# A change to a kernel

A Trainium2 kernel in raw Bass. Each change is traced through the code before it is run; then its result is given, and at the end why.

## The inputs

From the reference program:

~~~python
kernel_name = 'mk_macaron_d1_jaxref_r8_d4d0e9'
~~~

The reference program's inputs, by name, type and shape:

~~~text
L0_attn_hidden_states: float32 [2, 1024, 128]
L0_attn_mu_x: float32 [128]
L0_attn_W_x1: float32 [160, 128]
L0_attn_W_x2: float32 [128, 160]
L0_attn_x_bias: float32 [5, 128]
L0_attn_W_r: float32 [64, 128]
L0_attn_W_k: float32 [64, 128]
L0_attn_W_v: float32 [128, 128]
L0_attn_W_g: float32 [128, 128]
L0_attn_A_w: float32 [64, 128]
L0_attn_B_w: float32 [64, 64]
L0_attn_b_w: float32 [64]
L0_attn_bonus: float32 [4, 16]
L0_attn_gn_weight: float32 [128]
L0_attn_gn_bias: float32 [128]
L0_attn_W_o: float32 [128, 128]
L0_ffn_router_w: float32 [8, 128]
L0_ffn_w1: float32 [8, 512, 128]
L0_ffn_b1: float32 [8, 512]
L0_ffn_w2: float32 [8, 128, 512]
L0_ffn_b2: float32 [8, 128]
~~~

## The kernel

This version passes the check below. Parts that the changes do not touch are left out, as marked.

~~~python
from contextlib import ExitStack
import concourse.bass as bass
from concourse import mybir
ALU = mybir.AluOpType
ACT = mybir.ActivationFunctionType
AX = mybir.AxisListType
F32 = mybir.dt.float32
F32R = mybir.dt.float32r
P = 128
NB = 2
NT = 512
E, FC = 8, 4
BLOCKS = 8
SLOTS = E * FC
ALL = BLOCKS * SLOTS
KD, NH, NV = 16, 4, 32
NS, VG = 2, 16
RH = NS * NH
UNITS = 2 * NB
EPS = 1e-5
PREP = [None, 6, 34, 77, 119, 129, 172, 216]
UNIT = [37, 79, 121, 165]
PAUSE = (0, 0, 2, 2)
LAG = 3
EQ = 2
NQ = E // EQ
HS, QS, SS = 5, 8, 4
FP, PS, GS, VS = 3, 3, 6, 5
VD = 2
T_DEV, T_NRM, T_CHN, T_LO = 1, 2, 4, 5
T_LG, T_EXP, T_RT = 6, 7, 8
T_XM, T_Z, T_MUS, T_PR, T_SC = 5, 7, 9, 12, 18
T_HOLD, SC = T_PR + 3, 20
T_PO = T_SC + SC + 2
T_VAR, T_OUT = T_PO + 2, T_PO + 8
MIX = (1, 0, 2, 3, 4)
MUS_BANK, STATE_BANK = (0, 1, 2, 0, 1), (1, 2, 0)
C_ID, C_RED, C_CEN, C_AVG, C_BET, C_TIE = 0, 128, 256, 384, 512, 640
C_ALL = C_TIE + 64
W_X1, W_X2, W_X2B, W_R, W_K, W_A, W_B = 0, 160, 288, 416, 544, 672, 800
W_V, W_G, W_O = 928, 1056, 1184
W_RT = W_O + P
W_B1, W_B2 = W_RT + E, W_RT + E + E * FC
W_MU, W_XB = W_B2 + E, W_B2 + E + 1
W_BW, W_U, W_GW, W_GB = W_XB + 5, W_XB + 6, W_XB + 7, W_XB + 8
W_ALL = W_GB + 1
def step_of(i, n):
    t = n - UNIT[i]
    return t if t < T_HOLD else max(t - PAUSE[i], T_HOLD)
def slot_of(i, t):
    return UNIT[i] + t + (PAUSE[i] if t > T_HOLD else 0)
def gates_slot(k, c):
    if k == 0 and c < GS // EQ:
        return -1
    return max(4 * (k * E + (c + 1) * EQ - GS) + 4, PREP[k] + T_RT + 3 if k else 0)
def scan_at(t):
    j = t - T_SC
    return 4 * (j // 5) + j % 5 if 0 <= j < SC and j % 5 < 4 else None
def layernorms():
    starts = sorted([(PREP[k], 0, k) for k in range(1, BLOCKS)] + [(UNIT[i], 1, i) for i in range(UNITS)])
    place = {(kind, j): 1 + n for n, (_, kind, j) in enumerate(starts)}
    place[0, 0] = 0
    return [place[0, k] for k in range(BLOCKS)], [place[1, i] for i in range(UNITS)]
LN_FFN, LN_ATT = layernorms()
ROUTED = [1 + sum(PREP[k] + T_LG < slot_of(i, T_SC) for k in range(1, BLOCKS)) for i in range(UNITS)]
SCANNED = [0] + [sum(slot_of(i, T_SC) < PREP[k] for i in range(UNITS)) for k in range(1, BLOCKS)]
def home(k):
    return k // NB % 2, k % NB
def combine_slot(g):
    return 4 * g + {0: 10}.get(g, 7)
def in_parts(n):
    scans = any(slot_of(i, T_SC) - 3 <= n < slot_of(i, T_OUT) for i in range(UNITS))
    return n >= SLOTS and n % FC < FP and not scans
def parts_to(n):
    return sum(in_parts(k) for k in range(n))
PARTS = [n for n in range(ALL) if in_parts(n)]
def program(nc, xT_in, wexp_in, small_in, const_in, gate_dram, v_dram, out):
    with ExitStack() as ctx:
        def sb(name, shape, dt=F32):
            return ctx.enter_context(nc.sbuf_tensor(name, shape, dt))
        def sem(name):
            return ctx.enter_context(nc.semaphore(name))
        xT = sb("xT", [P, 2, NB, NT])
        pool_a = sb("pool_a", [P, 10 * NT])
        w1raw = pool_a[:, 0:E * NT].rearrange("p (e n) -> p e n", e=E)
        u = pool_a[:, 0:5 * NT].rearrange("p (i n) -> p i n", i=5)
        w1hi = sb("w1hi", [P, E, FC, P], F32R)
        w1lo = sb("w1lo", [P, E, FC, P], F32R)
        w2 = sb("w2", [P, E, FC, P])
# ... lines 90 to 93 left out
        mv = sb("mv", [P, 8, 2])
        bst = sb("bst", [P, 8, 6])
        std = sb("std", [P, 8])
        half = sb("half", [P, 1])
        rstd = sb("rstd", [P, 8])
        shift = sb("shift", [P, 8])
        xnt = sb("xnt", [P, 8, P])
# ... lines 101 to 106 left out
        w2hi = sb("w2hi", [P, E, FP, P], F32R)
        w2lo = sb("w2lo", [P, E, FP, P], F32R)
        G = sb("G", [P, GS, NT])
# ... lines 110 to 112 left out
        gy = sb("gy", [P, 2, NT])
# ... lines 114 to 123 left out
        S = pool_a[:, 5 * NT:5 * NT + SS * (NT + 1)].rearrange("p (a n) -> p a n", a=SS)
# ... lines 125 to 129 left out
        U = [ctx.enter_context(nc.psum_tensor(f"U{i}", [P, NT], F32)) for i in range(2)]
        Y = [ctx.enter_context(nc.psum_tensor(f"Y{i}", [P, NT], F32)) for i in range(2)]
        A = [ctx.enter_context(nc.psum_tensor(f"A{i}", [P, NT], F32)) for i in range(4)]
        ident = const[:, C_ID:C_ID + P]
        tie4 = const[:, C_TIE:C_TIE + 4 * E].rearrange("p (t e) -> p t e", e=E)
        def w(at, n, rows=slice(0, P)):
            return small[rows, at:at + n]
        x_in = [sem(f"x_in{k}") for k in range(UNITS)]
        w1_in, w2_in = [sem(f"w1_in{e}") for e in range(E)], [sem(f"w2_in{e}") for e in range(E)]
        vec_l, small_l, id_l, const_l = sem("vec_in"), sem("small_in"), sem("id_in"), sem("const_in")
        v_out, v_in = [sem(f"v_out{i}") for i in range(UNITS)], [sem(f"v_in{k}") for k in range(VS)]
        g_out = [sem(f"g_out{k}") for k in range(BLOCKS)]
        g_in = [sem(f"g_in{k}") for k in range(GS // EQ)]
        w1hi_s, w1lo_s, rw_r, out_done = sem("w1hi_s"), sem("w1lo_s"), sem("rw_r"), sem("out_done")
        ln_src, ln_mv, ln_var, ln_rsd, ln_rst, ln_nrm, ln_T = (sem(n) for n in ("ln_src", "ln_mv", "ln_var", "ln_rsd", "ln_rst", "ln_nrm", "ln_T"))
        xn_hi, xn_lo, xa_rdy = sem("xn_hi"), sem("xn_lo"), sem("xa_rdy")
        lg, lg_sub, p_exp, g_row, warm = sem("logits"), sem("logits_sub"), sem("p_exp"), sem("gate_rows_r"), sem("warm")
        half_s, hv_r, hr_r, hx_r, hr_p = (sem(n) for n in ("half_s", "hv_r", "hr_r", "hx_r", "hr_p"))
        up, h_f, h_lo, down = sem("up"), sem("h_f"), sem("h_lo"), sem("down")
        w2hi_s, w2lo_s = sem("w2hi_s"), sem("w2lo_s")
        comb, acc = sem("comb"), sem("acc")
        dch, pch = sem("dve_chain"), sem("carry_r")
        xa_zero, xa_prev, xm_r, z_p, z_r, mus, mterm, u_r = (sem(n) for n in ("xa_zero", "xa_prev", "xm_r", "z_p", "z_r", "mus", "mterm", "u_r"))
        pr, aw_r, q_r, k_r, quk_r, bet, bet_c, bv_r = (sem(n) for n in ("proj", "aw_r", "q_r", "k_r", "quk_r", "beta", "beta_c", "bv_r"))
        v_r, sg_t, sg_r, wb_r, e_r, dec_r = (sem(n) for n in ("v_r", "sg_t", "sg_r", "wb_r", "e_r", "dec_r"))
        vp, kv_r, st_r, qs_r, red, o_r, seed, s_zero = (sem(n) for n in ("vp", "kv_r", "st_r", "qs_r", "red", "o_r", "seed", "s_zero"))
        cen, sq_r, var_p, ysc_r, yoff_r, yo_r, yp, x_att = (sem(n) for n in ("cen", "sq_r", "var_p", "ysc_r", "yoff_r", "yo_r", "yp", "x_att"))
        block = ctx.enter_context(nc.Block())
        @block.sync
        def _(sp):
# ... lines 160 to 162 left out
            def rows_in(k):
                h, b = home(k)
                sp.dma_start(xT[:, h, b, :], xi[:, h, b]).then_inc(x_in[k], 16)
            def weights(e):
                sp.dma_start(w1raw[:, e, :], wi[:, e, 0]).then_inc(w1_in[e], 16)
                sp.dma_start(w2[:, e].rearrange("p f n -> p (f n)"), wi[:, e, 1]).then_inc(w2_in[e], 16)
            def gates_to_rows(k):
                b = k % NB
                sp.wait_ge(g_row, k + 1)
                for q4 in range(4):
                    sp.dma_start(gate_dram[k // NB][b * 32:b * 32 + 32, q4 * 32:q4 * 32 + 32],
                                 gate_T[q4 * 32:q4 * 32 + 32, b, :]).then_inc(g_out[k], 16)
            def gates_in(k, c):
                at = (k * E + c * EQ) % GS
                sp.wait_ge(g_out[k], 64)
                if k * E + (c + 1) * EQ > GS:
                    sp.wait_ge(comb, k * E + (c + 1) * EQ - GS)
                rows = gate_dram[k // NB].rearrange("(b k e t) p -> b k (e t p)", b=NB, k=NQ, e=EQ)
                sp.dma_start(G[:, at:at + EQ, :].rearrange("p e n -> p (e n)"),
                             rows[k % NB, c].partition_broadcast(P)).then_inc(g_in[at // EQ], 16)
            def values(i):
                sp.wait_ge(v_r, i + 1)
                for d in range(VD):
                    sp.dma_start(v_dram[i].rearrange("(r d) n -> r d n", d=VD)[:, d, :], v[:, :]).then_inc(v_out[i], 16)
                sp.wait_ge(v_out[i], 16 * VD)
                for m in range(VS):
                    n = i * VG + m
                    if n >= VS:
                        sp.wait_ge(vp, n - VS + 1)
                    sp.dma_start(vb[:, n % VS, :], value_rows(v_dram[i], m)).then_inc(v_in[n % VS], 16)
            def rows_out(k):
                h, b = home(k)
                sp.wait_ge(acc, (k + 1) * E)
                sp.dma_start(ov[:, h, b], xT[:, h, b, :]).then_inc(out_done, 16)
            rows_in(0)
            sp.dma_start(ident, const_in[:, C_ID:C_ID + P]).then_inc(id_l, 16)
            sp.dma_start(w(W_RT, W_ALL - W_RT), small_in[:, W_RT:W_ALL]).then_inc(vec_l, 16)
            weights(0)
            weights(1)
            sp.dma_start(const[:, C_ID + P:C_ALL], const_in[:, C_ID + P:C_ALL]).then_inc(const_l, 16)
            rows_in(1)
            for e in range(2, 4):
                weights(e)
            gates_to_rows(0)
            for c in range(GS // EQ):
                gates_in(0, c)
            for e in range(4, E):
                weights(e)
            rows_in(2)
            sp.dma_start(w(0, W_RT), small_in[:, 0:W_RT]).then_inc(small_l, 16)
            rows_in(3)
            for n in range(ALL):
                for i in range(UNITS):
                    if n == UNIT[i] + T_PR + 1:
                        values(i)
                for k in range(1, BLOCKS):
                    if n == PREP[k] + T_RT + 3:
                        gates_to_rows(k)
                for k in range(BLOCKS):
                    for c in range(NQ):
                        if n == gates_slot(k, c):
                            gates_in(k, c)
                for k in (4, 5):
                    if n == (k + 1) * SLOTS + 8:
                        rows_out(k)
            for k in (6, 7):
                rows_out(k)
            sp.wait_ge(out_done, 64)
        @block.tensor
        def _(pe):
            mm = pe.matmul
            def ffn_up(n):
                k, e, f = n // SLOTS, n // FC % E, n % FC
                if n >= 2:
                    pe.wait_ge(h_f, n - 1)
                if f == 0 and e == 0:
                    pe.wait_ge(xn_hi, k + 1)
                    pe.wait_ge(xn_lo, k + 1)
                if k == 0 and f == 0:
                    pe.wait_ge(w1hi_s, e + 1)
                    pe.wait_ge(w1lo_s, e + 1)
                dst = U[n % 2][:, :]
                mm(dst, w1lo[:, e, f, :], xhi[:, k % NB, :], start=True, stop=False)
                mm(dst, w1hi[:, e, f, :], xlo[:, k % NB, :], start=False, stop=False)
                mm(dst, w1hi[:, e, f, :], xhi[:, k % NB, :], start=False, stop=True).then_inc(up, 1)
            def ffn_down(n):
                g, f = n // FC, n % FC
                if g < E and f == 0:
                    pe.wait_ge(w2_in[g], 16)
                if f == 0 and g >= 2:
                    pe.wait_ge(comb, g - 1)
                dst, first, final = Y[g % 2][:, :], f == 0, f == FC - 1
                if in_parts(n):
                    at = PARTS.index(n) % PS
                    if g < 2 * E:
                        pe.wait_ge(w2lo_s, g % E + 1)
                    pe.wait_ge(h_lo, parts_to(n + 1))
                    mm(dst, w2lo[:, g % E, f, :], hid_hi[:, at, :], start=first, stop=False)
                    mm(dst, w2hi[:, g % E, f, :], hid_lo[:, at, :], start=False, stop=False)
                    mm(dst, w2hi[:, g % E, f, :], hid_hi[:, at, :], start=False, stop=final).then_inc(down, 1)
                else:
                    pe.wait_ge(h_f, n + 1)
                    mm(dst, w2[:, g % E, f, :], hid[:, n % HS, :], start=first, stop=final).then_inc(down, 1)
            def keep_clock(n):
                for _ in range(n):
                    mm(Y[1][:, :], hid[:, HS - 1, 0:P], hid[:, HS - 1, :], start=True, stop=True)
            def to_tokens(bank, k):
                half, b = home(k)
                for t in range(4):
                    last = pe.transpose(bank[:, t * P:(t + 1) * P], xT[:, half, b, t * P:(t + 1) * P], ident)
                last.then_inc(ln_src, 1)
            def to_channels(ln, bank):
                pe.wait_ge(ln_nrm, ln + 1)
                for t in range(4):
                    last = pe.transpose(bank[:, t * P:(t + 1) * P], xnt[:, ln % 2 * 4 + t, :], ident)
                last.then_inc(ln_T, 1)
            def logits(k):
                pe.wait_ge(xn_hi, k + 1)
                pe.wait_ge(xn_lo, k + 1)
                if k == 0:
                    pe.wait_ge(rw_r, 1)
                for t in range(4):
                    dst = A[3][:, t * 2 * E:(t + 1) * 2 * E]
                    for x in (xlo, xhi):
                        last = mm(dst, x[:, k % NB, t * P:(t + 1) * P], rwh[:, :, :].rearrange("p k e -> p (k e)"),
                                  start=(x is xlo), stop=(x is xhi))
                last.then_inc(lg, 1)
            def prepare(k, t):
                if t == 0:
                    if k < UNITS:
                        pe.wait_ge(x_in[k], 16)
                    else:
                        pe.wait_ge(x_att, k - UNITS + 1)
                    pe.wait_ge(lg_sub, k)
                    if SCANNED[k]:
                        pe.wait_ge(o_r, SCANNED[k])
                    to_tokens(A[3], k)
                if t == T_CHN:
                    to_channels(LN_FFN[k], A[3])
                if t == T_LG:
                    logits(k)
# ... lines 304 to 316 left out
            def proj(i, bank, at, c):
                mm(A[bank][:, :], w(at, P), u[:, c, :], start=True, stop=True).then_inc(pr, 1)
            def reduce(i, n):
                pe.wait_ge(qs_r, i * VG + 4 * n + 4)
                if n == 0:
                    pe.wait_ge(lg_sub, ROUTED[i])
                c0 = C_RED + 32 * n
                for c in range(4):
                    last = mm(A[3][32 * c:32 * c + 32, :], const[:, c0:c0 + 32], qs[:, (4 * n + c) % QS, :],
                              start=(n == 0), stop=(n == 3))
                last.then_inc(red, 1)
            def attend(i, t):
# ... lines 329 to 358 left out
                if t == T_PR + 1:
                    pe.wait_ge(aw_r, i + 1)
                    mm(A[0][:, :], w(W_B, P, slice(0, 64)), aw[0:64, :], start=True, stop=True).then_inc(wb_r, 1)
                    pe.wait_ge(q_r, i + 1)
                    pe.wait_ge(u_r, 5 * i + 4)
# ... lines 364 to 375 left out
                if t == T_VAR:
                    pe.wait_ge(sq_r, i + 1)
                    for c in range(4):
                        last = mm(A[1][:, c * NH:(c + 1) * NH], sq[:, c * P:(c + 1) * P], const[:, C_AVG:C_AVG + NH],
                                  start=True, stop=True)
                    last.then_inc(var_p, 1)
                if t == T_VAR + 4:
                    pe.wait_ge(hx_r, i + 1)
                    for c in range(4):
                        last = pe.transpose(A[1][:, c * P:(c + 1) * P], aw[:, c * P:(c + 1) * P], ident)
                    last.then_inc(hr_p, 1)
                if t == T_OUT:
                    pe.wait_ge(yo_r, i + 1)
                    mm(A[2][:, :], w(W_O, P), o[:, :], start=True, stop=True).then_inc(yp, 1)
            pe.wait_ge(warm, 1)
            keep_clock(2)
            pe.wait_ge(id_l, 16)
            pe.wait_ge(x_in[0], 16)
            to_tokens(A[0], 0)
            keep_clock(2)
            to_channels(0, A[0])
            keep_clock(1)
            for n in range(ALL):
                ffn_up(n)
                if n >= LAG:
                    ffn_down(n - LAG)
                if n == 0:
                    logits(0)
# ... lines 404 to 407 left out
            for last in range(LAG):
                ffn_down(ALL - LAG + last)
        @block.scalar
        def _(act):
            def split_w1(e):
                act.wait_ge(w1_in[e], 16)
                act.activation(w1hi[:, e].rearrange("p f n -> p (f n)"), w1raw[:, e, :], ACT.Copy).then_inc(w1hi_s, 1)
            def normalise(ln, bank):
                act.wait_ge(ln_rst, ln + 1)
                for t in range(4):
                    at = ln % 2 * 4 + t
                    last = act.activation(xnt[:, at, :], bank[:, t * P:(t + 1) * P], ACT.Identity,
                                          bias=shift[:, at:at + 1], scale=rstd[:, at:at + 1])
                last.then_inc(ln_nrm, 1)
            def ffn_hi(k, bank):
                act.wait_ge(ln_T, LN_FFN[k] + 1)
                if k >= NB:
                    act.wait_ge(up, (k - 1) * SLOTS)
                act.activation(xhi[:, k % NB, :], bank[:, :], ACT.Copy).then_inc(xn_hi, 1)
            def experts_exp(k):
                b = k % NB
                act.wait_ge(lg_sub, k + 1)
                act.activation(rt[:, 1, 4 * b:4 * b + 4].rearrange("p t e -> p (t e)"),
                               rt[:, 0, 4 * b:4 * b + 4].rearrange("p t e -> p (t e)"), ACT.Exp).then_inc(p_exp, 1)
            def relu(n):
                act.wait_ge(up, n + 1)
                if n >= HS:
                    act.wait_ge(down, n - HS + 1)
                bias = w(W_B1 + n % (E * FC), 1)
                if in_parts(n):
                    c = PARTS.index(n)
                    if c >= PS:
                        act.wait_ge(down, PARTS[c - PS] + 1)
                    act.activation(hid[:, n % HS, :], U[n % 2][:, :], ACT.Relu, bias=bias)
                    act.activation(hid_hi[:, c % PS, :], U[n % 2][:, :], ACT.Relu, bias=bias).then_inc(h_f, 1)
                else:
                    act.activation(hid[:, n % HS, :], U[n % 2][:, :], ACT.Relu, bias=bias).then_inc(h_f, 1)
            def split_w2(e):
                act.wait_ge(w2_in[e], 16)
                act.activation(w2hi[:, e].rearrange("p f n -> p (f n)"), w2[:, e, 0:FP].rearrange("p f n -> p (f n)"),
                               ACT.Copy).then_inc(w2hi_s, 1)
            def prepare(k, t):
                if t == T_NRM:
                    normalise(LN_FFN[k], A[3])
                if t == T_CHN:
                    ffn_hi(k, A[3])
                if t == T_EXP:
                    experts_exp(k)
            def fetch(i, m):
                n = i * VG + m
                act.wait_ge(vp, n - VS + 1)
                act.dma_start(vb[:, n % VS, :], value_rows(v_dram[i], m)).then_inc(v_in[n % VS], 16)
            def show(i, m):
                n = i * VG + m
                if m == 0:
                    act.wait_ge(bet_c, i + 1)
                if m == 1:
                    act.wait_ge(bv_r, i + 1)
                if m == 2:
                    act.wait_ge(sg_r, i + 1)
                if m >= 3:
                    act.wait_ge(st_r, n - 2)
                act.wait_ge(v_in[n % VS], 16 * (n // VS + 1))
                act.activation(A[STATE_BANK[m % 3]][:, :], vb[:, n % VS, :], ACT.Copy).then_inc(vp, 1)
            def attend(i, t):
                h, b = home(i)
                if t == T_NRM:
                    normalise(LN_ATT[i], A[0])
                m = scan_at(t + 1)
                if m is not None:
                    show(i, m)
                    if m >= 1 and m + VS - 1 < VG:
                        fetch(i, m + VS - 1)
                if t == T_CHN:
                    act.wait_ge(ln_T, LN_ATT[i] + 1)
                    if h == 1:
                        act.wait_ge(xa_prev, b + 1)
                    act.activation(xa[:, b, 1:NT + 1], A[0][:, :], ACT.Copy).then_inc(xa_rdy, 1)
                if t == T_Z:
                    act.wait_ge(z_p, 2 * i + 1)
                    act.activation(z0, A[1][:, :], ACT.Tanh).then_inc(z_r, 1)
                    act.wait_ge(z_p, 2 * i + 2)
                    act.activation(z1, A[2][0:32, :], ACT.Tanh).then_inc(z_r, 1)
                if t == T_PR:
                    act.wait_ge(pr, 5 * i + 1)
                    act.activation(aw[0:64, :], A[2][0:64, :], ACT.Tanh).then_inc(aw_r, 1)
                    act.wait_ge(pr, 5 * i + 2)
                    act.activation(q[0:64, :], A[2][64:P, :], ACT.Copy)
                    act.activation(q[64:P, :], A[2][64:P, :], ACT.Copy).then_inc(q_r, 1)
                    act.wait_ge(pr, 5 * i + 3)
                    act.activation(kk[:, :], A[1][:, :], ACT.Copy).then_inc(k_r, 1)
                if t == T_PR + 1:
                    act.wait_ge(wb_r, i + 1)
                    act.activation(dec[:, :], A[0][:, :], ACT.Exp, bias=w(W_BW, 1)).then_inc(e_r, 1)
                    act.wait_ge(pr, 5 * i + 4)
                    act.activation(v[:, :], A[2][:, :], ACT.Copy).then_inc(v_r, 1)
                if t == T_PR + 2:
                    act.wait_ge(bet, i + 1)
                    act.activation(quk[:, :], A[1][:, :], ACT.Copy).then_inc(bet_c, 1)
                    act.wait_ge(e_r, i + 1)
                    act.activation(dec[:, :], dec[:, :], ACT.Exp, scale=-1.0).then_inc(dec_r, 1)
                    act.wait_ge(pr, 5 * i + 5)
                    act.activation(sg[:, :], A[0][:, :], ACT.Tanh, scale=0.5).then_inc(sg_t, 1)
                if t == T_PO:
                    act.wait_ge(cen, i + 1)
                    act.activation(sq, A[0][:, :], ACT.Square).then_inc(sq_r, 1)
                    act.activation(y_off, sg[:, :], ACT.Identity, scale=w(W_GB, 1)).then_inc(yoff_r, 1)
                if t == T_VAR + 2:
                    act.wait_ge(hr_r, i + 1)
                    act.activation(aw[:, :].rearrange("p (t a h) -> p t a h", t=4, h=NH),
                                   hrow.rearrange("p (t a h) -> p t a h", a=1, h=NH).to_broadcast([P, 4, P // NH, NH]),
                                   ACT.Copy).then_inc(hx_r, 1)
            split_w1(0)
            normalise(0, A[0])
            ffn_hi(0, A[0])
            act.wait_ge(vec_l, 16)
            for n in range(ALL):
                relu(n)
                if n % 4 == 0 and n // 4 + 1 < E:
                    split_w1(n // 4 + 1)
                if n == 0:
                    experts_exp(0)
                if n % 4 == 2 and 1 <= n // 4 <= E:
                    split_w2(n // 4 - 1)
                for k in range(1, BLOCKS):
                    prepare(k, n - PREP[k])
                for i in range(UNITS):
                    attend(i, step_of(i, n))
        @block.vector
        def _(dve):
            count = [0]
            def link(ins):
                count[0] += 1
                ins.then_inc(dch, 1)
                dve.wait_ge(dch, count[0])
            def split_w1(e):
                dve.wait_ge(w1hi_s, e + 1)
                dve.tensor_tensor(w1lo[:, e].rearrange("p f n -> p (f n)"), w1raw[:, e, :],
                                  w1hi[:, e].rearrange("p f n -> p (f n)"), ALU.subtract).then_inc(w1lo_s, 1)
            def stats(ln, bank):
                dve.wait_ge(ln_src, ln + 1)
                t0 = ln % 2 * 4
                for t in range(4):
                    last = dve.bn_stats(bst[:, t0 + t, :], bank[:, t * P:(t + 1) * P])
                link(last)
                for t in range(4):
                    last = dve.bn_aggr(mv[:, t0 + t, :], bst[:, t0 + t, :])
                last.then_inc(ln_mv, 1)
                dve.wait_ge(ln_mv, ln + 1)
                dve.tensor_scalar(std[:, t0:t0 + 4], mv[:, t0:t0 + 4, 1], EPS, None, ALU.add).then_inc(ln_var, 1)
            def scales(ln):
                dve.wait_ge(ln_rsd, ln + 1)
                v = slice(ln % 2 * 4, ln % 2 * 4 + 4)
                dve.scalar_tensor_tensor(out=shift[:, v], in0=mv[:, v, 0], scalar=-1.0, in1=rstd[:, v],
                                         op0=ALU.mult, op1=ALU.mult).then_inc(ln_rst, 1)
            def ffn_lo(k, bank):
                dve.wait_ge(xn_hi, k + 1)
                dve.tensor_tensor(xlo[:, k % NB, :], bank[:, :], xhi[:, k % NB, :], ALU.subtract).then_inc(xn_lo, 1)
            def bc(x):
                return x.rearrange("p (t a) -> p t a", a=1).to_broadcast([P, 4, E])
            def flat(x):
                return x.rearrange("p t e -> p (t e)")
            def route(k, step):
                b = k % NB
                def r(n):
                    return rs[:, n, 4 * b:4 * b + 4]
                def m(n):
                    return rt[:, n, 4 * b:4 * b + 4]
                L = lsum[:, 4 * b:4 * b + 4]
                if step == 0:
# ... lines 578 to 580 left out
                    link(dve.tensor_reduce(r(0), L, AX.X, ALU.max))
                    dve.tensor_tensor(m(0), L, bc(r(0)), ALU.subtract).then_inc(lg_sub, 1)
                if step == 1:
                    dve.wait_ge(p_exp, k + 1)
# ... lines 585 to 612 left out
            def split_h(n):
                if n < ALL and in_parts(n):
                    c = PARTS.index(n) % PS
                    dve.wait_ge(h_f, n + 1)
                    dve.tensor_tensor(hid_lo[:, c, :], hid[:, n % HS, :], hid_hi[:, c, :], ALU.subtract).then_inc(h_lo, 1)
            def combine(g):
                k, e = g // E, g % E
                dve.wait_ge(down, (g + 1) * FC)
                if e % EQ == 0:
                    dve.wait_ge(g_in[g % GS // EQ], 16 * (g // GS + 1))
                if g >= 2:
                    dve.wait_ge(acc, g - 1)
                dve.scalar_tensor_tensor(out=gy[:, g % 2, :], in0=Y[g % 2][:, :], scalar=w(W_B2 + e, 1),
                                         in1=G[:, g % GS, :], op0=ALU.add, op1=ALU.mult).then_inc(comb, 1)
            def prepare(k, t):
                if t == 0:
                    stats(LN_FFN[k], A[3])
                if t == T_NRM:
                    scales(LN_FFN[k])
                if t == T_LO:
                    ffn_lo(k, A[3])
                if t == T_LG:
                    route(k, 0)
                if T_RT <= t < T_RT + 3:
                    for step in ((1, 2), (3, 4), (5,))[t - T_RT]:
                        route(k, step)
            def scan(i, m):
                n, (h, b) = i * VG + m, home(i)
                bank = A[STATE_BANK[m % 3]][:, :]
                dve.wait_ge(vp, n + 1)
                dve.tensor_tensor(bank, bank, kk[:, :], ALU.mult).then_inc(kv_r, 1)
                if n >= SS:
                    dve.wait_ge(qs_r, n - SS + 1)
# ... lines 646 to 650 left out
                dve.tensor_tensor_scan(S[:, n % SS, 1:NT + 1], dec[:, :], bank, carry[:, b, m:m + 1] if h else 0.0,
                                       ALU.mult, ALU.add).then_inc(st_r, 1)
            def attend(i, t):
                h, b = home(i)
                if t == 0:
                    stats(LN_ATT[i], A[0])
                if t == T_NRM:
                    scales(LN_ATT[i])
                if t == T_XM:
                    dve.wait_ge(xa_rdy, i + 1)
                    link(dve.tensor_tensor(delta, xa[:, b, 0:NT], xa[:, b, 1:NT + 1], ALU.subtract))
                    dve.scalar_tensor_tensor(out=xm, in0=delta, scalar=w(W_MU, 1),
                                             in1=xa[:, b, 1:NT + 1], op0=ALU.mult, op1=ALU.add).then_inc(xm_r, 1)
                if T_MUS <= t < T_MUS + 2:
                    for n in ((0, 1, 2), (3, 4))[t - T_MUS]:
                        dve.wait_ge(mus, 5 * i + n + 1)
                        dve.scalar_tensor_tensor(out=u[:, MIX[n], :], in0=A[MUS_BANK[n]][:, :], scalar=w(W_XB + MIX[n], 1),
                                                 in1=delta, op0=ALU.add, op1=ALU.mult).then_inc(mterm, 1)
                if t == T_PR:
                    dve.wait_ge(q_r, i + 1)
                    dve.wait_ge(k_r, i + 1)
                    dve.scalar_tensor_tensor(out=quk[:, :], in0=q[:, :], scalar=w(W_U, 1), in1=kk[:, :],
                                             op0=ALU.mult, op1=ALU.mult).then_inc(quk_r, 1)
                if t == T_PR + 2:
                    dve.wait_ge(v_r, i + 1)
                    dve.wait_ge(bet_c, i + 1)
                    dve.tensor_tensor(o[:, :], A[2][:, :], quk[:, :], ALU.mult).then_inc(bv_r, 1)
                    dve.wait_ge(sg_t, i + 1)
                    dve.scalar_tensor_tensor(out=sg[:, :], in0=sg[:, :], scalar=1.0, in1=A[0][:, :],
                                             op0=ALU.add, op1=ALU.mult).then_inc(sg_r, 1)
                if scan_at(t) is not None:
                    scan(i, scan_at(t))
                if t == T_PO - 1:
                    dve.wait_ge(red, 4 * i + 4)
                    dve.tensor_tensor(o[:, :], A[3][:, :], o[:, :], ALU.add).then_inc(o_r, 1)
                if t == T_PO:
                    dve.wait_ge(sq_r, i + 1)
                    dve.scalar_tensor_tensor(out=y_sc, in0=A[0][:, :], scalar=w(W_GW, 1), in1=sg[:, :],
                                             op0=ALU.mult, op1=ALU.mult).then_inc(ysc_r, 1)
                if t == T_VAR + 1:
                    dve.wait_ge(var_p, i + 1)
                    dve.tensor_scalar(hvar, A[1][:, 0:4 * NH], EPS, None, ALU.add).then_inc(hv_r, 1)
                if t == T_VAR + 5:
                    dve.wait_ge(hr_p, i + 1)
                    dve.wait_ge(ysc_r, i + 1)
                    dve.wait_ge(yoff_r, i + 1)
                    link(dve.tensor_tensor(y_sc, y_sc, A[1][:, :], ALU.mult))
                    dve.tensor_tensor(o[:, :], y_sc, y_off, ALU.add).then_inc(yo_r, 1)
                if t == T_OUT:
                    dve.wait_ge(yp, i + 1)
                    dve.scalar_tensor_tensor(out=xT[:, h, b, :], in0=A[2][:, :], scalar=0.5, in1=xT[:, h, b, :],
                                             op0=ALU.mult, op1=ALU.add).then_inc(x_att, 1)
            due = {combine_slot(g): g for g in range(BLOCKS * E)}
            link(dve.memset(xa[:, :, 0:1], 0.0))
            stats(0, A[0])
            dve.wait_ge(vec_l, 16)
            link(dve.tensor_copy(rwh[:, 0, :], w(W_RT, E)))
            dve.tensor_tensor(rwh[:, 1, :], w(W_RT, E), rwh[:, 0, :], ALU.subtract).then_inc(rw_r, 1)
            scales(0)
            split_w1(0)
            ffn_lo(0, A[0])
            for n in range(ALL):
                if n >= 1:
                    split_h(n - 1)
                if n in due:
                    combine(due[n])
                if n == 0:
                    route(0, 0)
                if n % 4 == 1 and n // 4 + 1 < E:
                    split_w1(n // 4 + 1)
                if n == 1:
                    dve.wait_ge(const_l, 16)
                    for step in range(1, 6):
                        route(0, step)
                for k in range(1, BLOCKS):
                    prepare(k, n - PREP[k])
                for i in range(UNITS):
                    attend(i, step_of(i, n))
            split_h(ALL - 1)
            combine(BLOCKS * E - 1)
        @block.gpsimd
        def _(pool):
            def add_y(g):
                h, b = home(g // E)
                pool.wait_ge(comb, g + 1)
                if g >= 1:
                    pool.wait_ge(acc, g)
                pool.tensor_tensor(xT[:, h, b, :], xT[:, h, b, :], gy[:, g % 2, :], ALU.add).then_inc(acc, 1)
            def deviation(ln):
                v = slice(ln % 2 * 4, ln % 2 * 4 + 4)
                pool.wait_ge(ln_var, ln + 1)
                pool.tensor_tensor(rstd[:, v], std[:, v], half[:, 0:1].to_broadcast([P, 4]), ALU.pow).then_inc(ln_rsd, 1)
            def split_w2(e):
                pool.wait_ge(w2hi_s, e + 1)
                pool.tensor_tensor(w2lo[:, e].rearrange("p f n -> p (f n)"), w2[:, e, 0:FP].rearrange("p f n -> p (f n)"),
                                   w2hi[:, e].rearrange("p f n -> p (f n)"), ALU.subtract).then_inc(w2lo_s, 1)
            def read_state(i, m):
                n, (h, b) = i * VG + m, home(i)
                pool.wait_ge(st_r, n + 1)
                if n >= QS:
                    pool.wait_ge(red, (n - QS) // 4 + 1)
                if h == 0:
                    pool.tensor_copy(carry[:, b, m:m + 1], S[:, n % SS, NT:NT + 1]).then_inc(pch, 1)
                else:
                    pool.wait_ge(seed, n - NB * VG + 1)
                pool.tensor_tensor(qs[:, n % QS, :], q[:, :], S[:, n % SS, 0:NT], ALU.mult).then_inc(qs_r, 1)
            def seed_state(i, m):
                n, b = i * VG + m, i % NB
                pool.wait_ge(pch, b * VG + m + 1)
                pool.wait_ge(qs_r, n - SS + 1)
                pool.tensor_copy(S[:, n % SS, 0:1], carry[:, b, m:m + 1]).then_inc(seed, 1)
            def attend(i, t):
                h, b = home(i)
                if T_MUS <= t < T_MUS + 2:
                    for n in ((0, 1, 2), (3, 4))[t - T_MUS]:
                        pool.wait_ge(mterm, 5 * i + n + 1)
                        pool.tensor_tensor(u[:, MIX[n], :], u[:, MIX[n], :], xa[:, b, 1:NT + 1], ALU.add).then_inc(u_r, 1)
                        if h == 0 and n == 4:
                            pool.wait_ge(u_r, 5 * i + 5)
                            pool.tensor_copy(xa[:, b, 0:1], xa[:, b, NT:NT + 1]).then_inc(xa_prev, 1)
                if t == T_VAR + 1:
                    pool.wait_ge(hv_r, i + 1)
                    pool.tensor_tensor(hrow, hvar, half[:, 0:1].to_broadcast([P, 4 * NH]), ALU.pow).then_inc(hr_r, 1)
                if t == T_SC:
                    if i == 0:
                        pool.wait_ge(w1lo_s, E)
                        pool.memset(S[:, :, 0:1], 0.0).then_inc(s_zero, 1)
                        pool.wait_ge(s_zero, 1)
                    if h == 1:
                        for m in range(2):
                            seed_state(i, m)
                m = scan_at(t)
                if m is not None:
                    read_state(i, m)
                    if h == 1 and m + 2 < VG:
                        seed_state(i, m + 2)
            due = {combine_slot(g): g for g in range(BLOCKS * E)}
            pool.memset(half[:, :], -0.5).then_inc(half_s, 1)
            pool.memset(hid[:, HS - 1, :], 0.0).then_inc(warm, 1)
            pool.wait_ge(half_s, 1)
            deviation(0)
            for n in range(ALL):
                for k in range(1, BLOCKS):
                    if n - PREP[k] == T_DEV:
                        deviation(LN_FFN[k])
                for i in range(UNITS):
                    if n - UNIT[i] == T_DEV:
                        deviation(LN_ATT[i])
                if n in due:
                    add_y(due[n])
                if n % 4 == 3 and 1 <= n // 4 <= E:
                    split_w2(n // 4 - 1)
                for i in range(UNITS):
                    attend(i, step_of(i, n))
            add_y(BLOCKS * E - 1)
def order(m):
    n, c = divmod(m, 4)
    return 4 * c + n
def value_rows(v_dram, m):
    j = order(m)
    return v_dram[VD * RH * j:VD * RH * (j + 1)].rearrange("(r a) n -> r a n", a=1).to_broadcast([VD * RH, KD // VD, NT])
def lay_out(d):
    import numpy as np
    f = np.float32
    x = np.asarray(d["L0_attn_hidden_states"])
    xT = np.ascontiguousarray(x.reshape(NB, 2, NT, P).transpose(3, 1, 0, 2).reshape(P, 2 * NB * NT))
    w1, w2 = np.asarray(d["L0_ffn_w1"]), np.asarray(d["L0_ffn_w2"])
# ... lines 818 to 826 left out
    for at, name in ((W_R, "W_r"), (W_K, "W_k"), (W_A, "A_w")):
        s[:, at:at + P] = np.tile(g[name].T, (1, NS))
    s[0:64, W_B:W_B + P] = np.tile(g["B_w"].T, (1, NS))
    for at, name in ((W_V, "W_v"), (W_G, "W_g")):
# ... lines 831 to 837 left out
    s[:, W_BW] = np.tile(g["b_w"], NS)
    s[:, W_U] = np.tile(g["bonus"].reshape(-1), NS)
    for at, name in ((W_GW, "gn_weight"), (W_GB, "gn_bias")):
# ... lines 841 to 853 left out
    c[:, C_TIE:C_TIE + 64] = np.tile(E - np.arange(E), 8)[None, :]
    return {"xT_dram": xT, "wexp_dram": wexp.reshape(P, -1), "small_dram": s, "const_dram": c}
def kernel(**inputs):
# ... lines 857 to 861 left out
    args = [nc.dram_tensor(n, a.shape, F32, kind="ExternalInput").ap() for n, a in arrays.items()]
    out = nc.dram_tensor("out_dram", (P, 2 * NB * NT), F32, kind="ExternalOutput").ap()
    gates = [nc.dram_tensor(f"gate_dram{s}", (NB * E * 4, P), F32).ap() for s in range(4)]
    values = [nc.dram_tensor(f"v_dram{i}", (VD * P, NT), F32).ap() for i in range(UNITS)]
# ... lines 866 to 870 left out
~~~

## The check

Each version is built for the chip and then run in the instruction-level simulator with its race detector on. The run must end, and the outputs must be finite and agree with the reference within bounds. A version can fail by a data race, a semaphore race, a deadlock, NaN or inf, wrong values, a read of memory that it has not written, or a refusal by the build. The simulator fills memory that was never written with NaN and refuses most reads of bytes that still belong to an earlier tile.

## Change 1, to the kernel above

~~~diff
--- before.py
+++ after.py
@@ -69,8 +69,8 @@
 def combine_slot(g):
     return 4 * g + {0: 10}.get(g, 7)
 def in_parts(n):
-    scans = any(slot_of(i, T_SC) - 3 <= n < slot_of(i, T_OUT) for i in range(UNITS))
-    return n >= SLOTS and n % FC < FP and not scans
+    scans = any(slot_of(i, T_SC) - 3 <= n < slot_of(i, T_PO if i == UNITS - 1 else T_OUT) for i in range(UNITS))
+    return n % FC < FP and not scans
 def parts_to(n):
     return sum(in_parts(k) for k in range(n))
 PARTS = [n for n in range(ALL) if in_parts(n)]
@@ -144,6 +144,7 @@
         ln_src, ln_mv, ln_var, ln_rsd, ln_rst, ln_nrm, ln_T = (sem(n) for n in ("ln_src", "ln_mv", "ln_var", "ln_rsd", "ln_rst", "ln_nrm", "ln_T"))
         xn_hi, xn_lo, xa_rdy = sem("xn_hi"), sem("xn_lo"), sem("xa_rdy")
         lg, lg_sub, p_exp, g_row, warm = sem("logits"), sem("logits_sub"), sem("p_exp"), sem("gate_rows_r"), sem("warm")
+        ln_dve, fin = sem("ln_dve"), sem("fin")
         half_s, hv_r, hr_r, hx_r, hr_p = (sem(n) for n in ("half_s", "hv_r", "hr_r", "hx_r", "hr_p"))
         up, h_f, h_lo, down = sem("up"), sem("h_f"), sem("h_lo"), sem("down")
         w2hi_s, w2lo_s = sem("w2hi_s"), sem("w2lo_s")
@@ -200,14 +201,14 @@
             weights(0)
             weights(1)
             sp.dma_start(const[:, C_ID + P:C_ALL], const_in[:, C_ID + P:C_ALL]).then_inc(const_l, 16)
+            for e in range(2, 4):
+                weights(e)
             rows_in(1)
-            for e in range(2, 4):
+            for e in range(4, E):
                 weights(e)
             gates_to_rows(0)
             for c in range(GS // EQ):
                 gates_in(0, c)
-            for e in range(4, E):
-                weights(e)
             rows_in(2)
             sp.dma_start(w(0, W_RT), small_in[:, 0:W_RT]).then_inc(small_l, 16)
             rows_in(3)
@@ -225,9 +226,13 @@
                 for k in (4, 5):
                     if n == (k + 1) * SLOTS + 8:
                         rows_out(k)
-            for k in (6, 7):
-                rows_out(k)
-            sp.wait_ge(out_done, 64)
+            rows_out(6)
+            h, b = home(7)
+            for c in range(2):
+                at = slice(c * NT // 2, (c + 1) * NT // 2)
+                sp.wait_ge(fin, c + 1)
+                sp.dma_start(ov[:, h, b, at], xT[:, h, b, at]).then_inc(out_done, 16)
+            sp.wait_ge(out_done, 80)
         @block.tensor
         def _(pe):
             mm = pe.matmul
@@ -237,12 +242,13 @@
                     pe.wait_ge(h_f, n - 1)
                 if f == 0 and e == 0:
                     pe.wait_ge(xn_hi, k + 1)
-                    pe.wait_ge(xn_lo, k + 1)
                 if k == 0 and f == 0:
                     pe.wait_ge(w1hi_s, e + 1)
                     pe.wait_ge(w1lo_s, e + 1)
                 dst = U[n % 2][:, :]
                 mm(dst, w1lo[:, e, f, :], xhi[:, k % NB, :], start=True, stop=False)
+                if f == 0 and e == 0:
+                    pe.wait_ge(xn_lo, k + 1)
                 mm(dst, w1hi[:, e, f, :], xlo[:, k % NB, :], start=False, stop=False)
                 mm(dst, w1hi[:, e, f, :], xhi[:, k % NB, :], start=False, stop=True).then_inc(up, 1)
             def ffn_down(n):
@@ -254,8 +260,8 @@
                 dst, first, final = Y[g % 2][:, :], f == 0, f == FC - 1
                 if in_parts(n):
                     at = PARTS.index(n) % PS
-                    if g < 2 * E:
-                        pe.wait_ge(w2lo_s, g % E + 1)
+                    if g < E:
+                        pe.wait_ge(w2lo_s, g + 1)
                     pe.wait_ge(h_lo, parts_to(n + 1))
                     mm(dst, w2lo[:, g % E, f, :], hid_hi[:, at, :], start=first, stop=False)
                     mm(dst, w2hi[:, g % E, f, :], hid_lo[:, at, :], start=False, stop=False)
@@ -266,14 +272,17 @@
             def keep_clock(n):
                 for _ in range(n):
                     mm(Y[1][:, :], hid[:, HS - 1, 0:P], hid[:, HS - 1, :], start=True, stop=True)
-            def to_tokens(bank, k):
+            def to_tokens(bank, k, late=None):
                 half, b = home(k)
                 for t in range(4):
-                    last = pe.transpose(bank[:, t * P:(t + 1) * P], xT[:, half, b, t * P:(t + 1) * P], ident)
+                    dst = late if late is not None and t >= 2 else bank
+                    last = pe.transpose(dst[:, t * P:(t + 1) * P], xT[:, half, b, t * P:(t + 1) * P], ident)
                 last.then_inc(ln_src, 1)
             def to_channels(ln, bank):
                 pe.wait_ge(ln_nrm, ln + 1)
                 for t in range(4):
+                    if ln == 0 and t == 2:
+                        pe.wait_ge(ln_dve, 1)
                     last = pe.transpose(bank[:, t * P:(t + 1) * P], xnt[:, ln % 2 * 4 + t, :], ident)
                 last.then_inc(ln_T, 1)
             def logits(k):
@@ -391,7 +400,7 @@
             keep_clock(2)
             pe.wait_ge(id_l, 16)
             pe.wait_ge(x_in[0], 16)
-            to_tokens(A[0], 0)
+            to_tokens(A[0], 0, A[2])
             keep_clock(2)
             to_channels(0, A[0])
             keep_clock(1)
@@ -414,7 +423,7 @@
                 act.activation(w1hi[:, e].rearrange("p f n -> p (f n)"), w1raw[:, e, :], ACT.Copy).then_inc(w1hi_s, 1)
             def normalise(ln, bank):
                 act.wait_ge(ln_rst, ln + 1)
-                for t in range(4):
+                for t in range(4 if ln else 2):
                     at = ln % 2 * 4 + t
                     last = act.activation(xnt[:, at, :], bank[:, t * P:(t + 1) * P], ACT.Identity,
                                           bias=shift[:, at:at + 1], scale=rstd[:, at:at + 1])
@@ -442,10 +451,6 @@
                     act.activation(hid_hi[:, c % PS, :], U[n % 2][:, :], ACT.Relu, bias=bias).then_inc(h_f, 1)
                 else:
                     act.activation(hid[:, n % HS, :], U[n % 2][:, :], ACT.Relu, bias=bias).then_inc(h_f, 1)
-            def split_w2(e):
-                act.wait_ge(w2_in[e], 16)
-                act.activation(w2hi[:, e].rearrange("p f n -> p (f n)"), w2[:, e, 0:FP].rearrange("p f n -> p (f n)"),
-                               ACT.Copy).then_inc(w2hi_s, 1)
             def prepare(k, t):
                 if t == T_NRM:
                     normalise(LN_FFN[k], A[3])
@@ -523,12 +528,8 @@
             act.wait_ge(vec_l, 16)
             for n in range(ALL):
                 relu(n)
-                if n % 4 == 0 and n // 4 + 1 < E:
-                    split_w1(n // 4 + 1)
                 if n == 0:
                     experts_exp(0)
-                if n % 4 == 2 and 1 <= n // 4 <= E:
-                    split_w2(n // 4 - 1)
                 for k in range(1, BLOCKS):
                     prepare(k, n - PREP[k])
                 for i in range(UNITS):
@@ -541,14 +542,18 @@
                 ins.then_inc(dch, 1)
                 dve.wait_ge(dch, count[0])
             def split_w1(e):
+                if e >= 1:
+                    dve.wait_ge(w1_in[e], 16)
+                    dve.tensor_copy(w1hi[:, e].rearrange("p f n -> p (f n)"), w1raw[:, e, :]).then_inc(w1hi_s, 1)
                 dve.wait_ge(w1hi_s, e + 1)
                 dve.tensor_tensor(w1lo[:, e].rearrange("p f n -> p (f n)"), w1raw[:, e, :],
                                   w1hi[:, e].rearrange("p f n -> p (f n)"), ALU.subtract).then_inc(w1lo_s, 1)
-            def stats(ln, bank):
+            def stats(ln, bank, late=None):
                 dve.wait_ge(ln_src, ln + 1)
                 t0 = ln % 2 * 4
                 for t in range(4):
-                    last = dve.bn_stats(bst[:, t0 + t, :], bank[:, t * P:(t + 1) * P])
+                    src = late if late is not None and t >= 2 else bank
+                    last = dve.bn_stats(bst[:, t0 + t, :], src[:, t * P:(t + 1) * P])
                 link(last)
                 for t in range(4):
                     last = dve.bn_aggr(mv[:, t0 + t, :], bst[:, t0 + t, :])
@@ -624,6 +629,16 @@
                     dve.wait_ge(acc, g - 1)
                 dve.scalar_tensor_tensor(out=gy[:, g % 2, :], in0=Y[g % 2][:, :], scalar=w(W_B2 + e, 1),
                                          in1=G[:, g % GS, :], op0=ALU.add, op1=ALU.mult).then_inc(comb, 1)
+            def finish():
+                g = BLOCKS * E - 1
+                h, b = home(BLOCKS - 1)
+                dve.wait_ge(down, (g + 1) * FC)
+                dve.wait_ge(acc, g)
+                for c in range(2):
+                    at = slice(c * NT // 2, (c + 1) * NT // 2)
+                    link(dve.scalar_tensor_tensor(out=gy[:, g % 2, at], in0=Y[g % 2][:, at], scalar=w(W_B2 + g % E, 1),
+                                                  in1=G[:, g % GS, at], op0=ALU.add, op1=ALU.mult))
+                    dve.tensor_tensor(xT[:, h, b, at], xT[:, h, b, at], gy[:, g % 2, at], ALU.add).then_inc(fin, 1)
             def prepare(k, t):
                 if t == 0:
                     stats(LN_FFN[k], A[3])
@@ -702,11 +717,15 @@
                                              op0=ALU.mult, op1=ALU.add).then_inc(x_att, 1)
             due = {combine_slot(g): g for g in range(BLOCKS * E)}
             link(dve.memset(xa[:, :, 0:1], 0.0))
-            stats(0, A[0])
+            stats(0, A[0], A[2])
             dve.wait_ge(vec_l, 16)
             link(dve.tensor_copy(rwh[:, 0, :], w(W_RT, E)))
             dve.tensor_tensor(rwh[:, 1, :], w(W_RT, E), rwh[:, 0, :], ALU.subtract).then_inc(rw_r, 1)
             scales(0)
+            for t in (2, 3):
+                last = dve.tensor_scalar(xnt[:, t, :], A[2][:, t * P:(t + 1) * P], mv[:, t, 0:1], rstd[:, t:t + 1],
+                                         ALU.subtract, ALU.mult)
+            last.then_inc(ln_dve, 1)
             split_w1(0)
             ffn_lo(0, A[0])
             for n in range(ALL):
@@ -727,7 +746,7 @@
                 for i in range(UNITS):
                     attend(i, step_of(i, n))
             split_h(ALL - 1)
-            combine(BLOCKS * E - 1)
+            finish()
         @block.gpsimd
         def _(pool):
             def add_y(g):
@@ -741,6 +760,9 @@
                 pool.wait_ge(ln_var, ln + 1)
                 pool.tensor_tensor(rstd[:, v], std[:, v], half[:, 0:1].to_broadcast([P, 4]), ALU.pow).then_inc(ln_rsd, 1)
             def split_w2(e):
+                pool.wait_ge(w2_in[e], 16)
+                pool.tensor_copy(w2hi[:, e].rearrange("p f n -> p (f n)"),
+                                 w2[:, e, 0:FP].rearrange("p f n -> p (f n)")).then_inc(w2hi_s, 1)
                 pool.wait_ge(w2hi_s, e + 1)
                 pool.tensor_tensor(w2lo[:, e].rearrange("p f n -> p (f n)"), w2[:, e, 0:FP].rearrange("p f n -> p (f n)"),
                                    w2hi[:, e].rearrange("p f n -> p (f n)"), ALU.subtract).then_inc(w2lo_s, 1)
@@ -789,6 +811,7 @@
             pool.memset(hid[:, HS - 1, :], 0.0).then_inc(warm, 1)
             pool.wait_ge(half_s, 1)
             deviation(0)
+            split_w2(0)
             for n in range(ALL):
                 for k in range(1, BLOCKS):
                     if n - PREP[k] == T_DEV:
@@ -798,11 +821,10 @@
                         deviation(LN_ATT[i])
                 if n in due:
                     add_y(due[n])
-                if n % 4 == 3 and 1 <= n // 4 <= E:
-                    split_w2(n // 4 - 1)
+                if n % 4 == 0 and n // 4 + 1 < E:
+                    split_w2(n // 4 + 1)
                 for i in range(UNITS):
                     attend(i, step_of(i, n))
-            add_y(BLOCKS * E - 1)
 def order(m):
     n, c = divmod(m, 4)
     return 4 * c + n
~~~

### Trace

1. The diff in order.
- `in_parts`: slots below 32 become parts; the last unit's exclusion ends at T_PO. Touches `hid_hi`, `hid_lo`, `h_lo`, `PARTS`.
- New semaphores `ln_dve`, `fin`.
- SP: all weights are queued before `gates_to_rows(0)`; `rows_in(1)` follows `weights(3)`; the last block leaves in two halves on `fin`; the total is 80.
- PE: the `xn_lo` wait moves after the first matmul; w2lo is waited for g < E; `to_tokens` and `to_channels` of ln 0 use A[2] and `ln_dve`.
- ACT: ln 0 normalises two chunks; `split_w1(1..7)` and `split_w2` leave.
- DVE: it makes w1hi for e >= 1, `stats` reads A[2], two `tensor_scalar` writes go to xnt, and `finish` replaces the last combine.
- Pool: it makes w2hi, its `split_w2` schedule moves earlier, and the last `add_y` goes.

2. Parts range. slot_of(0,18) = 55, so unit 0 excludes from 52. Slots 0..51 with n % 4 < 3 are now parts. For unit 3, T_PO = 40 gives 165+40+2 = 207 where T_OUT gave 215. New late parts are 208, 209, 210, 212, 213, 214. Every user (relu, split_h, ffn_down) calls the same functions, so the `h_lo` counts agree: `parts_to(n + 1)` is the number of splits up to n.

3. Can the three-slot ring be overwritten early? n = 0,1,2 are c = 0,1,2. n = 4 is c = 3 and waits `down` >= 1, meaning ffn_down(0), whose matmuls read slot 0 and waited `h_lo` 1, so DVE has read it too. At 208 the slot's previous user is before the scan, long down. At 212 the wait is `down` >= 209, for slot 208. `hid` slot n % 5 is rewritten by relu(n+5) after `down` n+1, which implies h_lo(n). The ring holds.

4. Does the opening deadlock? PE trip 3 runs ffn_down(0): w2_in[0], w2lo_s >= 1, h_lo >= 1. Pool does split_w2(0) before its loop; it needs only w2_in[0] after deviation(0), and deviation(0) needs DVE stats. DVE trip 0 has route(0,0), needing logits that PE issues in trip 0; trip 1 starts with split_h(0), needing relu(0). So ffn_down(0) proceeds. relu(4) needs `down` 1 from PE trip 3, which holds no relu(4) dependence: ffn_up(3) waits h_f 2.

5. Pool's schedule: split_w2(e) at 4(e-1), so e = 1..7 at 0,4,...,24; with e = 0 that makes eight increments. PE needs w2lo_s e+1 in trip 4e+3. Middle: e = 4 at Pool trip 12, behind add_y(0) and add_y(1) (combine slots 10 and 11). Those need `down` 8, PE trip 10, and PE first needs e = 4 in trip 19. Last: e = 7 at trip 24, behind add_y(3) in trip 19 and add_y(4) in trip 23, against PE trip 31. For g >= 8 no wait is written, but all 32 early slots have f = 0..2 in parts, so PE already passed w2lo_s 8. The w2lo subtract reads w2hi after `pool.wait_ge(w2hi_s, e + 1)`, the wait the Trainium skill, in "GPSIMD Engine Reference", says is needed where another core wrote the bytes; here the partitions are the core's own, and the wait orders the two instructions all the same.

6. Two writers of `w1hi_s`: is that a semaphore race? ACT adds the first. DVE's split_w1(0) waits `w1hi_s` >= 1 before split_w1(1) adds the second, so increment 1 precedes 2, and later ones are all DVE's. PE waits e+1 at ffn_up(4e); DVE runs split_w1(e) in trip 4e-3. For e = 1 that is trip 1, after split_h(0), and for e = 7 trip 25 against PE trip 28. The copy's result is waited before the subtract reads it.

7. w1raw shares pool_a with u and S. ACT no longer reads e >= 1, so all remaining late readers are DVE. Pool's memset of S waits `w1lo_s` E, behind the subtracts. DVE writes u from slot 46, after slot 25, on its own queue and after many waits including `link`s. Weight DMAs wrote it before w1_in, which DVE now waits itself for e >= 1. Covered.

8. LN 0. PE transposes chunks 0,1 into A[0], 2,3 into A[2]; one `ln_src` increment on the last. MATMULs complete in program order, per the Trainium skill's TensorE page. Stats then read both. `scales(0)` waits ln_rsd 1, covering rstd; mv was covered by ln_mv 1. The new tensor_scalar takes A[2] from PSUM, two [P,1] fp32 scalars of equal dtype, and gives (x - mean) * rstd in fp32 SBUF: legal and the same value as Identity with shift. PE writes A[0] chunks 0,1 after ln_nrm, when ACT is done with that bank; DVE is then in A[2], another bank. Chunks 2,3 wait `ln_dve` 1. ACT next touches A[0] after ln_T. A[2]'s next PE use lies at unit 0, beyond ln_dve. xnt slots 2,3 are rewritten by ln 2, gated by a later DVE ln_rst.

9. Moved `xn_lo`: the first matmul reads w1lo and xhi only, both waited; the second reads xlo after the wait. Accumulation in U is not disturbed. DVE's ffn_lo needs xn_hi and its own prior work, not this `up`. The old xlo is protected by ACT's `up` wait before xn_hi, which DVE waits for.

10. SP: gates_to_rows(0) now queues behind weights that need no wait. DVE wants g_in in trip 10, while g_row comes from trip 1; no cycle. rows_in(1) is waited by PE in trip 6 and has no predecessor wait.

11. `finish`. combine_slot(62) = 255 is in the loop, 63 would be 259, so it is not. finish waits down 256 and acc 63; add_y(62) runs at Pool trip 255, so acc tops at 63 and xT plus gy[1] (last read by add_y(61)) are free. G slot 63 % 6 = 3 arrived with pair 62,63, waited by combine(62). No one waits comb 64: PE's largest is 62, gates_in's 58, Pool's `add_y` 63. Each half links gy before adding. Columns 0:256 leave after fin 1, while DVE works on 256:512. Output increments: 4,5,6 give 48, halves 32, total 80.

12. Late parts against attend: DVE trip n does split_h(n-1) before attend waits. At 212, relu needs PE trip 211, which needs h_lo(208) from DVE trip 209. PE's var_p in trip 209 depends on ACT trip 207. Every dependence points to an equal or earlier trip. The declarations of hid_hi, y_sc and sq are left out, as is part of attend; no printed line makes them share bytes.

13. Numerics: three f32r products replace the fp32 one for block 0, as in later blocks; w2hi comes from a copy that rounds to the F32R tile, like rwh. Nothing suggests a bound is passed.

14. Forecast: a pass. The riskiest new access is ffn_down(0) reading Pool-made w2hi and w2lo at the start; `pe.wait_ge(w2lo_s, g + 1)` closes it. The residual risk is hidden aliasing in the left-out allocations.

Verdict before the run: it passes the check (chance of passing: 86 in 100).

### Result

The version passed the check.

## Why change 1 passed

A near version failed with a data race:

~~~text
PsumBankConflict: PSUM bank conflict (core 0): Activation READ(A0) and the earlier DVE READ(A0) both use PSUM bank 4, partitions 0-31, and nothing orders them: the earlier instruction is DVE instruction #15 and engine Activation is only synchronized with DVE instructions through #13.
[cut]
~~~

From that version to this one:

~~~diff
--- before.py
+++ after.py
@@ -273,8 +273,9 @@
                 for _ in range(n):
                     mm(Y[1][:, :], hid[:, HS - 1, 0:P], hid[:, HS - 1, :], start=True, stop=True)
-            def to_tokens(bank, k):
+            def to_tokens(bank, k, late=None):
                 half, b = home(k)
                 for t in range(4):
-                    last = pe.transpose(bank[:, t * P:(t + 1) * P], xT[:, half, b, t * P:(t + 1) * P], ident)
+                    dst = late if late is not None and t >= 2 else bank
+                    last = pe.transpose(dst[:, t * P:(t + 1) * P], xT[:, half, b, t * P:(t + 1) * P], ident)
                 last.then_inc(ln_src, 1)
             def to_channels(ln, bank):
@@ -400,5 +401,5 @@
             pe.wait_ge(id_l, 16)
             pe.wait_ge(x_in[0], 16)
-            to_tokens(A[0], 0)
+            to_tokens(A[0], 0, A[2])
             keep_clock(2)
             to_channels(0, A[0])
@@ -548,9 +549,10 @@
                 dve.tensor_tensor(w1lo[:, e].rearrange("p f n -> p (f n)"), w1raw[:, e, :],
                                   w1hi[:, e].rearrange("p f n -> p (f n)"), ALU.subtract).then_inc(w1lo_s, 1)
-            def stats(ln, bank):
+            def stats(ln, bank, late=None):
                 dve.wait_ge(ln_src, ln + 1)
                 t0 = ln % 2 * 4
                 for t in range(4):
-                    last = dve.bn_stats(bst[:, t0 + t, :], bank[:, t * P:(t + 1) * P])
+                    src = late if late is not None and t >= 2 else bank
+                    last = dve.bn_stats(bst[:, t0 + t, :], src[:, t * P:(t + 1) * P])
                 link(last)
                 for t in range(4):
@@ -716,5 +718,5 @@
             due = {combine_slot(g): g for g in range(BLOCKS * E)}
             link(dve.memset(xa[:, :, 0:1], 0.0))
-            stats(0, A[0])
+            stats(0, A[0], A[2])
             dve.wait_ge(vec_l, 16)
             link(dve.tensor_copy(rwh[:, 0, :], w(W_RT, E)))
@@ -722,5 +724,5 @@
             scales(0)
             for t in (2, 3):
-                last = dve.tensor_scalar(xnt[:, t, :], A[0][:, t * P:(t + 1) * P], mv[:, t, 0:1], rstd[:, t:t + 1],
+                last = dve.tensor_scalar(xnt[:, t, :], A[2][:, t * P:(t + 1) * P], mv[:, t, 0:1], rstd[:, t:t + 1],
                                          ALU.subtract, ALU.mult)
             last.then_inc(ln_dve, 1)
~~~

The place that breaks most easily is the opening layer norm, whose normalisation is split between two engines. `scales(0)` raises `ln_rst`, which releases ACT's `normalise(0, A[0])`. DVE then runs its `tensor_scalar` for chunks 2 and 3 with nothing ordering the two engines.

In the near version both read A[0]. Counting DVE compute instructions from 1, `scales(0)` is #13 and the `tensor_scalar` for t = 3 is #15. That matches the message: ACT is "only synchronized with DVE instructions through #13", and #15 reads A0 in bank 4. Reading disjoint columns does not help. The PSUM page forbids two engines in one bank and quadrant at once, two reads included, and the message applies the same rule.

In this version `to_tokens(A[0], 0, A[2])` puts chunks 2 and 3 in another bank, `stats(0, A[0], A[2])` follows them, and `tensor_scalar` reads `A[2][:, t * P:(t + 1) * P]`. PE writes A[0] again only after `ln_nrm`, when ACT has left the bank, and `pe.wait_ge(ln_dve, 1)` holds chunks 2 and 3 until DVE has written xnt.

The other risks close too: Pool's w2lo through `pe.wait_ge(w2lo_s, g + 1)`, the second writer of `w1hi_s` through DVE's wait on ACT's first increment, and the tail through `fin`.

On a chip. No chip run of this version is shown, and a pass in the simulator leaves that open.

The trace in hindsight. The forecast was right. Step 8 came nearest to the cause: it placed DVE in A[2], "another bank", the separation the near version lacks. It set this against PE's writes to A[0] after `ln_nrm`, however, and did not name the ACT and DVE reads that run unordered after `ln_rst`. Step 8 is false where it says "the same value as Identity with shift": `(x - mean) * rstd` and `x * rstd + shift` agree algebraically but round differently, so bits may differ. The other counts hold: late parts 208 to 210 and 212 to 214, `split_w2(7)` in trip 24, `finish` on `down` 256 and `acc` 63, and 80 output increments. Step 14 ranked `w2lo_s` above the shared bank. Step 12 rested partly on left-out declarations and part of `attend`. The pass settles in the simulator that doubt and step 13's doubt about the bounds.

To carry over. When one engine's PSUM work is split between two engines, check that their halves lie in different banks or quadrants or are ordered: disjoint columns and read-only access do not prevent a bank conflict. Also check that the next PE write to each bank and quadrant is ordered after every other engine's earlier use of that bank and quadrant.
